# A change to a kernel

A Trainium2 kernel in raw Bass. Each change is traced through the code before it is run; then its result is given, and at the end why.

## The inputs

From the reference program:

~~~python
kernel_name = 'mk_adj_resnorm_d2_adj_r2_4769e9'
~~~

The reference program's inputs, by name, type and shape:

~~~text
x: float32 [32, 256, 128]
adj: int32 [32, 256, 256]
L0_gnn_W: float32 [128, 128]
L0_gnn_b: float32 [128]
L0_gnn_a: float32 [64, 1]
L1_gnn_W1: float32 [64, 128]
L1_gnn_b1: float32 [64]
L1_gnn_g1: float32 [64]
L1_gnn_be1: float32 [64]
L1_gnn_W2: float32 [1, 64]
L1_gnn_b2: float32 [1]
L1_gnn_Wg: float32 [128, 128]
L1_gnn_bg: float32 [128]
L1_gnn_gg: float32 [128]
L1_gnn_beg: float32 [128]
L1_gnn_Wt: float32 [128, 256]
L1_gnn_bt: float32 [128]
~~~

## The kernel

This version passes the check below. Parts that the changes do not touch are left out, as marked.

~~~python
from contextlib import ExitStack
import concourse.bass as bass
from concourse import mybir
ALU = mybir.AluOpType
ACT = mybir.ActivationFunctionType
AX = mybir.AxisListType
F32 = mybir.dt.float32
I32 = mybir.dt.int32
P = 128
EPS = 1e-5
MASKED = -float(2 ** 53)
ABS_BITS = 0x7FFFFFFF
def gnn_pair_kernel(nc, x, adj, W0, b0, a0, W1, b1, g1, be1, W2, b2, Wg, bg, gg, beg, Wt, bt, out):
    B, N, C = x.shape
    O = W1.shape[0]
    DH = a0.shape[0] // 2
    H = C // DH
    NT = N // P
    TILES = B * NT
    HALF = N // 2
    RING = N + HALF
    GI = 16
    CH = GI * HALF
    BANK = 512
    CHUNKS = N // GI
    PAIRS = CHUNKS // 2
    ND = 4
    HC = CH // 2
    KEPT_EVEN = (3, 7)
    REDONE = [k for k in range(PAIRS) if k not in KEPT_EVEN]
    KEPT = [(k, tp) for k in range(PAIRS) for tp in range(2) if tp or k in KEPT_EVEN]
    NK, NR, KB = len(KEPT), len(REDONE), 5
    ACT_ODD = (3,)
    MASK_AT = 6
    EVENS, ODDS, SQUARES = 0, B * PAIRS + 1, 2 * B * PAIRS + 1
    WIN = 2 * (PAIRS - 1)
    assert NK % KB == 0 and NR % 2 == 0
    assert N == 2 * P and C == P and 2 * O == P and CHUNKS == 16 and HC == 2 * BANK
    scratch = nc.dram_tensor("ring_scores", (B, N * HALF), F32)
    kept = nc.dram_tensor("kept_h", (B, NK, P, HC), F32)
    with ExitStack() as ctx:
# ... lines 42 to 45 left out
        def sem(name):
            return ctx.enter_context(nc.semaphore(name))
        rows = sb("rows", [P, TILES, C])
        ring = sb("ring", [P, B * RING])
        yt = sb("yt", [P, B * N])
        diff = sb("diff", [P, ND, CH])
# ... lines 52 to 54 left out
        w1t = sb("w1t", [P, O])
        w0v = sb("w0v", [P, C + H])
        wgt = sb("wgt", [P, P])
        wtt = sb("wtt", [P, 3, P])
        par = sb("par", [P, 64])
# ... lines 60 to 68 left out
        btb = sb("btb", [P, C])
# ... lines 70 to 72 left out
        pt = ring[:, 8192:8192 + NT * H * N].rearrange("p (t h n) -> p t h n", t=NT, h=H)
        xi = [diff[:, 0, q * 256:(q + 1) * 256].rearrange("p (t c) -> p t c", t=NT) for q in range(2)]
        xit = [diff[:, 0, 512 + q * 256:512 + (q + 1) * 256] for q in range(2)]
        hval = [diff[:, 0, 1024 + q * 256:1280 + q * 256].rearrange("p (t c) -> p t c", t=NT) for q in range(2)]
        sums = diff[:, 1, 0:2 * N]
        attn = diff[:, 1, 768:768 + N]
        rden = diff[:, 1, 560:560 + NT * H]
        first_of_head = diff[:, 1, 576:576 + H]
        ones = diff[:, 1, 512:544]
# ... lines 82 to 87 stand in the diff
        sring = sb("sring", [P, BANK])
        prob = sb("prob", [P, NT, N])
        probt = sb("probt", [P, NT, N])
        agg = sb("agg", [P, NT, C])
# ... lines 92 to 101 stand in the diff
        hp = ps[1][:, 0:NT * (C + H)].rearrange("p (t n) -> p t n", t=NT)
        outp = ps[1][:, 512:768]
        denp = ps[1][:, 768:1024]
        rowp = ps[1][:, 512:768]
        denr = ps[1][:, 768:768 + NT * H]
        ptp = [ps[2], ps[3]]
        hps = ps
        srp = ps[2][:, 0:BANK]
        scp = ps[2][:, BANK:2 * BANK]
        ppt = ps[3][:, 0:BANK]
        agp = ps[3][:, BANK:BANK + 256]
        yp = ps[3][:, BANK + 256:2 * BANK]
        w_loaded = sem("w_loaded")
        ident_zero = sem("ident_zero")
# ... lines 116 to 122 stand in the diff
        v_ready = sem("v_ready")
        v_copied = sem("v_copied")
        cb_ready = sem("cb_ready")
        cb_copied = sem("cb_copied")
        b0b_loaded = sem("b0b_loaded")
        xi_loaded = [sem(f"xi_loaded_{q}") for q in range(2)]
        adj_loaded = [sem(f"adj_loaded_{q}") for q in range(2)]
# ... lines 130 to 133 left out
        hp_ready = sem("hp_ready")
        hval_ready = sem("hval_ready")
        ei_read = sem("ei_read")
# ... lines 137 to 178 left out
        par_loaded = sem("par_loaded")
# ... lines 180 to 183 left out
        b_h = sem("b_h")
        b_copy = sem("b_copy")
        b_kept = sem("b_kept")
        sr_ready = sem("sr_ready")
# ... lines 188 to 205 left out
        y_copied = sem("y_copied")
# ... lines 207 to 215 left out
        xs_ready = sem("xs_ready")
        xs_ready_act = sem("xs_ready_act")
        o_ready = sem("o_ready")
        r_ready = sem("r_ready")
# ... lines 220 to 226 left out
        def ring_ap(off, dims):
            return bass.AP(ring, off, [[B * RING, P]] + dims)
        def pair_windows(b, j):
            k, tp = j // 2, j % 2
            base = b * RING + HALF * tp + 8 * k
            step = HALF // 2
            xj = ring_ap(base + 1, [[step, 2], [1, 8], [1, HALF]])
            xi_ = ring_ap(base, [[step, 2], [1, 8], [0, HALF]])
            return xj, xi_
        def odds_before(b, k):
            return b * (PAIRS - len(ACT_ODD)) + k - sum(a < k for a in ACT_ODD)
# ... lines 238 to 241 left out
        def _(sp):
            rows_in = x.rearrange("b n c -> (b n) c").rearrange("(t p) c -> p t c", p=P)
            def load_l0(b, q):
                if not isinstance(b, int) or b >= 2:
                    sp.wait_ge(xit_ready, b - 1)
                    sp.wait_ge(em_ready, 2 * b - 2)
                sp.dma_start(xi[q], x[b, :, :].rearrange("(t p) c -> p t c", p=P)).then_inc(xi_loaded[q], 16)
                sp.dma_start(adjt[:, q, :].rearrange("p (t n) -> p t n", t=NT),
                             adj[b, :, :].rearrange("(t p) n -> p t n", p=P)).then_inc(adj_loaded[q], 16)
            load_l0(0, 0)
            load_l0(1, 1)
# ... lines 253 to 258 stand in the diff
            def keep(b, i):
                sp.wait_ge(kept_copied, b * NK + i + 1)
                sp.dma_start(kept[b, i, :, :], tokeep[i % KB]).then_inc(kept_stored[i % KB], 16)
            with sp.Fori(0, B) as b:
                for i in range(NK):
                    keep(b, i)
            for q in range(KB):
                sp.wait_ge(kept_stored[q], 16 * B * NK // KB)
            sp.wait_ge(params_ready, 1)
            def load_kept(b, i, free):
                if not free:
                    ago, last = (0, i - KB) if i >= KB else (1, i - KB + NK)
                    sp.wait_ge(sr_ready, (b - ago) * PAIRS + KEPT[last][0] + 1)
                sp.dma_start(keptb[i % KB], kept[b, i, :, :]).then_inc(kept_loaded[i % KB], 16)
            def load_adj2(b, first):
                if not first:
                    sp.wait_ge(sc_masked, b)
                sp.dma_start(adjt[:, 0, :].rearrange("p (t n) -> p t n", t=NT),
                             adj[b, :, :].rearrange("(t p) n -> p t n", p=P)).then_inc(adj2_loaded, 16)
            def store_scores(b):
                sp.wait_ge(sr_copied, b + 1)
                for t in range(4):
                    sp.dma_start(scratch[b, t * (N // 4) * HALF:(t + 1) * (N // 4) * HALF].rearrange("(p n) -> p n", p=16),
                                 sring[32 * t:32 * t + 16, :]).then_inc(sr_stored, 16)
            def load_blocks(b, first):
                sp.wait_ge(sr_stored, 64 * (b + 1))
                if not first:
                    sp.wait_ge(sc_ready, b)
                else:
                    sp.wait_ge(ub_zero, 1)
                base = b * (N * HALF)
                for n, (off, width) in enumerate([(0, P - 1), (P - 1, P), (P * (HALF - 1) + N - 1, P),
                                                  (P * (HALF - 1) + P - 1, P)]):
                    dst = ub[:, n, P - width:P]
                    sp.dma_start(dst, bass.AP(scratch, base + off, [[HALF - 1, P], [1, width]])).then_inc(u_loaded, 16)
            def graph(b, lead=False, first=False):
                for k in range(PAIRS):
# ... lines 296 to 307 left out
            with sp.Fori(2, B) as b:
# ... lines 309 to 312 left out
            def store(g, q):
                sp.wait_ge(on_ready, g + 1)
                sp.wait_ge(on_ready_act, g + 1)
                sp.dma_start(out.rearrange("b n c -> (b n) c")[bass.ds(g * 4 * P, 4 * P), :].rearrange("(t p) c -> p t c", p=P),
                             onorm[q].rearrange("p (t c) -> p t c", t=4)).then_inc(out_stored[q], 16)
            with sp.Fori(0, TILES // 4 - 3, 4) as g:
                for q in range(4):
                    store(g + q, q)
            for q in range(4):
                sp.wait_ge(out_stored[q], 4 * (TILES // 4))
        @block.gpsimd
        def _(pool):
            nc.gpsimd.memset(ident[:, :], 0.0).then_inc(ident_zero, 1)
# ... lines 326 to 331 stand in the diff
                last = nc.gpsimd.affine_select(out=band[:, n, :], in_=band[:, n, :], compare_op=ALU.is_ge, fill=0.0,
                                               base=base, pattern=[[step, P]], channel_multiplier=cm)
            last.then_inc(band_ready, 1)
            nc.gpsimd.memset(ub[:, :, :], 0.0).then_inc(ub_zero, 1)
            nc.gpsimd.memset(first_of_head, 0.0).then_inc(pick_zero, 1)
            pool.wait_ge(pick_zero, 1)
            nc.gpsimd.affine_select(out=first_of_head, in_=first_of_head, compare_op=ALU.not_equal, fill=1.0, base=0,
                                    pattern=[[-DH, H]], channel_multiplier=1).then_inc(pick_ready, 1)
            def mask_blocks(b):
                pool.wait_ge(u_loaded, 64 * (b + 1))
                nc.gpsimd.tensor_tensor(ub[:, :, :], ub[:, :, :], band[:, :, :], ALU.mult).then_inc(u_masked, 1)
# ... lines 343 to 379 stand in the diff
            def exps(b, q, t, first=False):
                if t == 0:
                    act.wait_ge(bias_ready, b + 1)
                    if not first:
                        act.wait_ge(pt_ready, 2 * b - 2)
                for h in range(H):
                    c = slice(t * 1024 + h * N, t * 1024 + (h + 1) * N)
                    nc.scalar.activation(ex[q][:, c], em[q][:, c], ACT.Exp, bias=l0s[q][:, 4, t, h:h + 1])
                    last = nc.scalar.activation(em[q][:, c], em[q][:, c], ACT.Exp, scale=0.2,
                                                bias=l0s[q][:, 5, t, h:h + 1])
                last.then_inc(exp_done, 1)
            def copy_weights(b, t, first=False):
# ... lines 392 to 394 left out
                nc.scalar.activation(pt[:, :, :, t * P:(t + 1) * P],
                                     ptp[t][:, :].rearrange("p (j h n) -> p j h n", j=NT, h=H),
# ... lines 397 to 417 left out
            with act.Fori(2, B - 3, 2) as b:
# ... lines 419 to 426 left out
            def to_ring(g, q):
                act.wait_ge(ln_tr, g + 1)
                src = ps[q][:, 0:BANK].rearrange("p (b n) -> p b n", b=2)
# ... lines 430 to 432 left out
            with act.Fori(0, TILES // 4 - 1, 2) as g:
                to_ring(g, 0)
                to_ring(g + 1, 1)
            def column(n):
                return bass.AP(yt, n, [[B * N, P], [1, 1]])
            def absolute(b, j):
                act.wait_ge(sub_done, b * CHUNKS + j + 1)
                buf = diff[:, j % ND, :]
                if j % 2 == 0:
                    nc.scalar.activation(buf, buf, ACT.Abs, accum_out=column(EVENS + b * PAIRS + j // 2)).then_inc(abs_even, 1)
                else:
                    nc.scalar.activation(buf, buf, ACT.Abs).then_inc(abs_odd_act, 1)
            def keep_h(b, k, tp, first):
# ... lines 446 to 449 left out
                if tp:
                    nc.scalar.activation(tokeep[i % KB], src, ACT.Identity,
                                         accum_out=column(ODDS + b * PAIRS + k)).then_inc(kept_copied, 1)
                else:
                    nc.scalar.activation(tokeep[i % KB], src, ACT.Copy).then_inc(kept_copied, 1)
            def sum_h(b, k, tp, first=False):
# ... lines 456 to 461 left out
                nc.scalar.activation(h, h, ACT.Square, bias=par[:, 53:54],
                                     accum_out=column(SQUARES + 2 * (b * PAIRS + k) + tp)).then_inc(odd_done if tp else even_done, 1)
            def graph_sums(b, first=False):
                for k in range(PAIRS):
# ... lines 466 to 472 left out
            with act.Fori(1, B) as b:
                graph_sums(b)
            act.wait_ge(st_small, 11)
            nc.scalar.activation(par[:, 36:37], par[:, 35:36], ACT.Sqrt).then_inc(st_act, 1)
            act.wait_ge(st_small, 15)
            nc.scalar.activation(par[:, 41:42], par[:, 39:40], ACT.Abs).then_inc(st_act, 1)
# ... lines 479 to 481 left out
            def evacuate(b, k, lead=False):
                n, r = b * PAIRS + k, REDONE.index(k)
                act.wait_ge(b_h, b * NR + r + 1)
                if not (lead and k < 2):
                    act.wait_ge(sr_ready, n - 1)
                nc.scalar.activation(hcopy[:, r % 2, :], hps[r % 2][:, :], ACT.Copy)
                nc.scalar.activation(habs[:, 2 * (k % 2), :], hps[r % 2][:, :], ACT.Abs, scale=par[:, 38:39],
                                     bias=par[:, 39:40]).then_inc(b_copy, 1)
            def kept_absolutes(b, k, lead=False):
                n = b * PAIRS + k
                if not (lead and k < 2):
                    act.wait_ge(sr_ready, n - 1)
                for i, (pair_, tp) in enumerate(KEPT):
                    if pair_ == k:
                        act.wait_ge(kept_loaded[i % KB], 16 * (NK // KB) * b + 16 * (i // KB) + 16)
                        nc.scalar.activation(habs[:, 2 * (k % 2) + tp, :], keptb[i % KB], ACT.Abs, scale=par[:, 38:39],
                                             bias=par[:, 39:40]).then_inc(b_kept, 1)
            def take_scores(b, first):
                act.wait_ge(sr_ready, PAIRS * (b + 1))
# ... lines 501 to 515 left out
            def y_out(b):
                act.wait_ge(y_ready, b + 1)
                nc.scalar.activation(bass.AP(yt, b * N, [[B * N, P], [1, N]]), yp, ACT.Identity,
                                     bias=par[:, 5:6]).then_inc(y_copied, 1)
            def graph(b, lead=False, first=False, last=False):
                for k in range(PAIRS):
                    if k in REDONE:
                        evacuate(b, k, lead)
                    if k < PAIRS - 1:
# ... lines 525 to 541 left out
            with act.Fori(2, B - 1) as b:
# ... lines 543 to 546 left out
            aggt_out(B - 2)
            y_out(B - 2)
            exponentials(B - 1)
            probs_out(B - 1)
            aggt_out(B - 1)
            y_out(B - 1)
            act.wait_ge(d_small, 2)
            nc.scalar.activation(small[:, 10:11], small[:, 9:10], ACT.Sqrt).then_inc(d_sqrt, 1)
# ... lines 555 to 573 stand in the diff
            def norm_out(g, q, first=False):
                if not first:
                    act.wait_ge(out_stored[q], 4 * (g - q))
                for t in (2, 3):
                    last = nc.scalar.activation(onorm[q][:, t * C:(t + 1) * C],
                                                bass.AP(rows, (g * 4 + t) * C, [[TILES * C, P], [1, C]]), ACT.Identity,
                                                scale=bass.AP(rstd, g * 4 + t, [[TILES, P], [1, 1]]),
                                                bias=bass.AP(row_stat, (g * 4 + t) * 6, [[TILES * 6, P], [1, 1]]))
# ... lines 582 to 584 left out
            with act.Fori(4, TILES // 4 - 3, 4) as g:
# ... lines 586 to 588 left out
        def _(pe):
            pe.wait_ge(ident_done, 1)
            pe.wait_ge(w_loaded, 64)
            tw = ps[0]
            nc.tensor.transpose(tw[:, 0:P], w0raw, ident[:, :])
            nc.tensor.transpose(tw[:, P:P + O], wraw[0:O, 0, :], ident[0:O, 0:O])
            nc.tensor.transpose(tw[:, 2 * P:3 * P], wraw[:, 1, :], ident[:, :])
# ... lines 596 to 602 stand in the diff
            nc.tensor.matmul(ps[1][:, 512:512 + H], vjb[:, 0, :], ablk[:, H:2 * H], start=False, stop=True).then_inc(cb_ready, 1)
            pe.wait_ge(v_copied, 1)
            def turn_x(b, q, first=False):
                pe.wait_ge(xi_loaded[q], 8 * (b - q) + 16)
                if not first:
                    pe.wait_ge(ei_read, b)
                    pe.wait_ge(hval_ready, b)
# ... lines 610 to 612 left out
            def project_x(b, q, first=False):
                pe.wait_ge(xit_copied, b + 1)
                for t in range(NT):
                    last = nc.tensor.matmul(hp[:, t, :], xit[q][:, t * P:(t + 1) * P], w0v[:, :], start=True, stop=True)
                last.then_inc(hp_ready, 1)
                if not first:
                    pe.wait_ge(em_ready, 2 * b)
                for h in range(H):
                    last = nc.tensor.matmul(ejp[:, h, :], vjb[:, h, :], xit[q], start=True, stop=True)
                last.then_inc(ej_ready, 1)
            def transpose_weights(b, q, t, first=False):
# ... lines 624 to 626 left out
                for jt in range(NT):
                    for h in range(H):
# ... lines 629 to 632 left out
            def weighted_sums(b, q, first=False):
# ... lines 634 to 639 left out
                for dst, values in ((outp, True), (denp, False)):
                    for jt in range(NT):
                        for h in range(H):
                            w = hval[q][:, jt, h * DH:(h + 1) * DH] if values else ones
                            last = nc.tensor.matmul(dst[h * DH:(h + 1) * DH, :], w, pt[:, jt, h, :],
                                                    start=(jt == 0), stop=(jt == NT - 1))
                last.then_inc(out_ready, 1)
            def sums_to_rows(b):
# ... lines 648 to 650 left out
                for t in range(NT):
                    last = nc.tensor.matmul(denr[:, t * H:(t + 1) * H], sums[:, N + t * P:N + (t + 1) * P], first_of_head,
# ... lines 653 to 673 left out
            with pe.Fori(2, B - 3, 2) as b:
# ... lines 675 to 681 left out
            def transpose_rows(g, q, first=False):
# ... lines 683 to 685 left out
                for t in range(4):
                    last = nc.tensor.transpose(ps[q][:, t * P:(t + 1) * P], onorm[q][:, t * P:(t + 1) * P], ident[:, :])
# ... lines 688 to 690 left out
            with pe.Fori(2, TILES // 4 - 1, 2) as g:
# ... lines 692 to 694 left out
            def project(j, buf):
                for m in range(4):
                    half, bank = m % 2, m // 2
                    last = nc.tensor.matmul(hps[buf][half * O:(half + 1) * O, bank * BANK:(bank + 1) * BANK],
                                            w1t[:, :], diff[:, j % ND, m * BANK:(m + 1) * BANK], start=True, stop=True)
                return last
            def stat_chunk(b, j, first=False):
                m, k = b * PAIRS + j // 2, j // 2
# ... lines 703 to 712 left out
            nc.tensor.matmul(ps[3][:, 0:1], agg[:, 1, :], par[:, 52:53], start=True, stop=True).then_inc(shift_half, 1)
# ... lines 714 to 716 left out
            with pe.Fori(1, B) as b:
# ... lines 718 to 722 left out
            nc.tensor.matmul(ps[2][:, 0:1], diag[:, :], par[:, 48:49], start=True, stop=False)
            nc.tensor.matmul(ps[2][:, 0:1], agg[:, 1, :], par[:, 20:21], start=False, stop=True).then_inc(st_pe, 1)
            pe.wait_ge(st_small, 7)
            nc.tensor.matmul(ps[2][:, 512:514], diag[:, :], par[:, 28:30], start=True, stop=True).then_inc(st_pe, 1)
            pe.wait_ge(st_small, 18)
            nc.tensor.matmul(ps[2][:, 0:2], agg[0:O, 0, :], par[0:O, 42:44], start=True, stop=True).then_inc(st_pe, 1)
            pe.wait_ge(params_ready, 1)
            def score_products(k):
                for w in (wlin, wabs):
                    for t in range(4):
# ... lines 733 to 738 left out
                        last = nc.tensor.matmul(srp[32 * t:32 * t + 32, :], w[:, WIN - 2 * k:WIN - 2 * k + 32],
                                                src[:, (t % 2) * BANK:(t % 2 + 1) * BANK],
                                                start=(k == 0 and w is wlin), stop=(k == PAIRS - 1 and w is wabs),
                                                skip_group_check=True)
                last.then_inc(sr_ready, 1)
            def pair(b, k, lead=False):
                if k in REDONE:
                    r = REDONE.index(k)
                    pe.wait_ge(b_abs, b * NR + r + 1)
                    if not (lead and r < 2):
                        pe.wait_ge(b_copy, b * NR + r - 1)
                    project(r % 2, r % 2).then_inc(b_h, 1)
                if k or not lead:
                    pe.wait_ge(b_copy, b * NR + sum(r < k for r in REDONE))
# ... lines 753 to 755 left out
                    score_products((k - 1) % PAIRS)
            def scores(b):
# ... lines 758 to 760 left out
                for n, m in enumerate((0, 2, 1, 3)):
# ... lines 762 to 774 left out
            def aggregate(b):
                pe.wait_ge(probt_copied, b + 1)
                for t in range(NT):
                    for jt in range(NT):
                        last = nc.tensor.matmul(agp[:, t * C:(t + 1) * C], probt[:, jt, t * P:(t + 1) * P],
                                                bass.AP(rows, (NT * b + jt) * C, [[TILES * C, P], [1, C]]),
# ... lines 781 to 790 left out
            def graph(b, lead=False, first=False):
                for k in range(PAIRS):
# ... lines 793 to 806 left out
            with pe.Fori(2, B) as b:
                graph(b)
            pe.wait_ge(b_copy, B * NR)
            pe.wait_ge(b_kept, B * NK)
            score_products(PAIRS - 1)
            transpose_probs(B - 2)
            aggregate(B - 2)
            transpose_agg(B - 2)
            second_projection(B - 2)
            scores(B - 1)
            transpose_probs(B - 1)
            aggregate(B - 1)
# ... lines 819 to 852 stand in the diff
            v.tensor_copy(w0tr, tw[:, 0:P]).then_inc(w_copied, 1)
            v.tensor_copy(w1t[:, :], tw[:, P:P + O])
            v.tensor_copy(wgt[:, :], tw[:, 2 * P:3 * P])
            v.tensor_copy(wtt[:, 0, :], tw[:, 3 * P:4 * P])
            v.tensor_scalar(wtt[:, 1, :], tw[:, 4 * P:5 * P], 0.505, None, ALU.mult)
            v.tensor_scalar(wtt[:, 2, :], tw[:, 4 * P:5 * P], 0.495, None, ALU.mult)
            v.tensor_copy(w0v[:, 0:C], w0raw)
            dve.wait_ge(v_ready, 1)
            dve.wait_ge(cb_ready, 1)
            v.tensor_copy(w0v[:, C:C + H], ps[1][:, 0:H])
            v.tensor_copy(vjb, bass.AP(ps[1], H, [[2 * BANK, P], [1, H], [0, P]]))
            v.tensor_copy(biasrow[:, C:C + H], ps[1][:, 512:512 + H])
            dve.wait_ge(b0b_loaded, 16)
            v.tensor_copy(biasrow[:, 0:C], b0b).then_inc(v_copied, 1)
            dve.wait_ge(v_copied, 1)
            def bcast(ap, dims):
                return bass.AP(ap.tensor, ap.offset, [list(ap.ap[0])] + dims)
# ... lines 870 to 873 left out
            def masked_ej(b, q, first=False):
# ... lines 875 to 877 left out
                if not first:
                    dve.wait_ge(pmax_done, 2 * b - 2)
                for t in range(NT):
                    v.tensor_tensor(em[q][:, t * 1024:(t + 1) * 1024].rearrange("p (h n) -> p h n", h=H), ejp,
                                    bcast(mneg[:, t * N:(t + 1) * N], [[0, H], [1, N]]), ALU.add).then_inc(em_ready, 1)
            def values(b, q, first=False):
                dve.wait_ge(hp_ready, b + 1)
# ... lines 885 to 890 stand in the diff
                v.tensor_tensor(ex[q][:, c], ex[q][:, c], em[q][:, c], ALU.max).then_inc(pmax_done, 1)
            def maxima(b, q, first=False):
                k = l0s[q]
                for t in range(NT):
# ... lines 895 to 903 stand in the diff
                dve.wait_ge(l0_small, 4 * b + 1)
                v.scalar_tensor_tensor(out=k[:, 3], in0=k[:, 2], scalar=0.2, in1=k[:, 2], op0=ALU.mult,
                                       op1=ALU.max).then_inc(l0_small, 1)
                dve.wait_ge(l0_small, 4 * b + 2)
                v.tensor_tensor(k[:, 6], k[:, 2], k[:, 3], ALU.subtract).then_inc(l0_small, 1)
                v.scalar_tensor_tensor(out=k[:, 7], in0=k[:, 2], scalar=0.2, in1=k[:, 3], op0=ALU.mult,
                                       op1=ALU.subtract).then_inc(l0_small, 1)
# ... lines 911 to 914 left out
                v.scalar_tensor_tensor(out=k[:, 5], in0=k[:, 1], scalar=-0.2, in1=k[:, 7], op0=ALU.mult,
                                       op1=ALU.add).then_inc(bias_ready, 1)
            def add_rows(b):
# ... lines 918 to 920 left out
                v.tensor_tensor(attn.rearrange("p (h d) -> p h d", d=DH), rowp.rearrange("p (h d) -> p h d", d=DH),
                                bcast(rden, [[1, NT * H], [0, DH]]), ALU.mult).then_inc(attn_ready, 1)
                dve.wait_ge(attn_ready, b + 1)
                both = bass.AP(rows, NT * C * b, [[TILES * C, P], [1, NT * C]])
                v.tensor_tensor(both, both, attn, ALU.add).then_inc(row_ready, 1)
            def row_statistics(b):
                dve.wait_ge(row_ready, b + 1)
                for t in range(NT):
                    v.bn_stats(bass.AP(row_stat, (NT * b + t) * 6, [[TILES * 6, P], [1, 6]]),
                               bass.AP(rows, (NT * b + t) * C, [[TILES * C, P], [1, C]])).then_inc(row_stats, 1)
            def attend(b, q, start=False, end=False):
                if not (start and b == 0):
                    weights(b - 1, 1 - q, 1)
                if not start:
                    add_rows(b - 2)
                if not end:
                    mask(b + 1, 1 - q)
                    masked_ej(b + 1, 1 - q, start and b == 0)
# ... lines 939 to 951 stand in the diff
            with dve.Fori(2, B - 3, 2) as b:
                attend(b, 0)
                attend(b + 1, 1)
            attend(B - 2, 0)
            attend(B - 1, 1, end=True)
            weights(B - 1, 1, 1)
            for b in (B - 2, B - 1):
                add_rows(b)
                row_statistics(b)
            def row_moments(base, done, ready):
                me, mo = row_stat[:, :, 1], row_stat[:, :, 4]
                ve, vo = row_stat[:, :, 2], row_stat[:, :, 5]
                v.tensor_tensor(mu[:, :], me, mo, ALU.add).then_inc(done, 1)
                v.tensor_tensor(rstd[:, :], ve, vo, ALU.add).then_inc(done, 1)
                v.tensor_tensor(me, me, mo, ALU.subtract).then_inc(done, 1)
                dve.wait_ge(done, base + 3)
                v.tensor_tensor(me, me, me, ALU.mult).then_inc(done, 1)
                v.tensor_scalar(rstd[:, :], rstd[:, :], 1.0 / C, EPS, ALU.mult, ALU.add).then_inc(done, 1)
                v.tensor_scalar(mu[:, :], mu[:, :], 0.5, None, ALU.mult).then_inc(done, 1)
                dve.wait_ge(done, base + 6)
                v.scalar_tensor_tensor(out=rstd[:, :], in0=me, scalar=0.25, in1=rstd[:, :], op0=ALU.mult,
                                       op1=ALU.add).then_inc(ready, 1)
# ... lines 974 to 978 left out
            def norm_rows(g, q, first=False):
                if not first:
                    dve.wait_ge(ln_tr, g - 1)
                for t in range(4):
                    last = v.tensor_scalar(onorm[q][:, t * C:(t + 1) * C], bass.AP(rows, (g * 4 + t) * C, [[TILES * C, P], [1, C]]),
                                           bass.AP(mu, g * 4 + t, [[TILES, P], [1, 1]]),
                                           bass.AP(rstd, g * 4 + t, [[TILES, P], [1, 1]]), ALU.subtract, ALU.mult)
                last.then_inc(ln_row, 1)
                dve.wait_ge(ln_row, g + 1)
                v.tensor_scalar(bass.AP(rows, g * 4 * C, [[TILES * C, P], [1, 4 * C]]), onorm[q], 1.0, None,
# ... lines 989 to 991 left out
            with dve.Fori(2, TILES // 4 - 1, 2) as g:
# ... lines 993 to 997 left out
            def subtract(b, j):
                xj, xi_ = pair_windows(b, j)
                v.tensor_tensor(chunk4(diff[:, j % ND, :]), xj, xi_, ALU.subtract).then_inc(sub_done, 1)
            def subtract_half(j):
                off = j * (B // 2) * RING
                v.tensor_tensor(diff[:, j % ND, :].rearrange("p (g i) -> p g i", i=HALF),
                                ring_ap(off + HALF, [[RING, B // 2], [1, HALF]]),
                                ring_ap(off, [[RING, B // 2], [1, HALF]]), ALU.subtract).then_inc(sub_done, 1)
            def absolute_odd(b, j):
                dve.wait_ge(sub_done, b * CHUNKS + j + 1)
                bits = diff[:, j % ND, :].bitcast(I32)
                v.tensor_scalar(bits, bits, ABS_BITS, None, ALU.bitwise_and).then_inc(abs_odd, 1)
            half_stat = prob[:, 0, 0:24].rearrange("p (n s) -> p n s", s=6)
            def half_statistics(j):
                dve.wait_ge(h_ready, B * CHUNKS + j + 1)
                for bank in range(2):
                    last = v.bn_stats(half_stat[:, 2 * j + bank, :], hps[j][:, bank * BANK:(bank + 1) * BANK])
                last.then_inc(half_done, 1)
            def graph_stats(b, first=False, last=False):
                for k in range(PAIRS):
# ... lines 1018 to 1028 left out
            for half in range(2):
                v.tensor_copy(agg[:, 1, half * O:(half + 1) * O], w1t[:, :])
# ... lines 1031 to 1034 left out
            v.tensor_scalar(par[:, 52:53], yt[:, EVENS:EVENS + 1], -1.0 / CH, None, ALU.mult).then_inc(shift_sum, 1)
            dve.wait_ge(shift_half, 1)
            v.tensor_copy(par[:, 53:54], ps[3][:, 0:1]).then_inc(shift_ready, 1)
            graph_stats(0, first=True)
            with dve.Fori(1, B - 1) as b:
# ... lines 1040 to 1044 left out
            dve.wait_ge(odd_done, B * PAIRS)
            dve.wait_ge(even_done, B * PAIRS)
            col = [par[:, i:i + 1] for i in range(64)]
# ... lines 1048 to 1053 left out
            v.tensor_reduce(col[20], yt[:, EVENS:EVENS + B * PAIRS], AX.X, ALU.add)
            v.tensor_reduce(col[48], yt[:, ODDS:ODDS + B * PAIRS], AX.X, ALU.add)
            v.tensor_reduce(col[49], yt[:, SQUARES:SQUARES + 2 * B * PAIRS], AX.X, ALU.add).then_inc(done, 1)
            for half in range(2):
                v.tensor_copy(diag[0:O, half * O:(half + 1) * O], ident[0:O, 0:O])
                v.tensor_copy(diag[O:P, half * O:(half + 1) * O], ident[O:P, O:P])
            v.bn_aggr(par[:, 22:24], prob[:, 0, 0:24])
# ... lines 1061 to 1066 left out
            v.tensor_tensor(col[25], col[24], col[53], ALU.add)
# ... lines 1068 to 1073 left out
            v.scalar_tensor_tensor(out=col[30], in0=col[25], scalar=-0.5 * pairs, in1=col[49], op0=ALU.mult, op1=ALU.add)
            v.tensor_tensor(col[31], col[27], col[23], ALU.add).then_inc(done, 1)
            at(6)
            v.scalar_tensor_tensor(out=col[28], in0=col[31], scalar=-n128, in1=col[30], op0=ALU.mult,
                                   op1=ALU.add).then_inc(done, 1)
            dve.wait_ge(st_pe, 2)
            v.tensor_tensor(col[32], col[24], col[24], ALU.mult)
            v.scalar_tensor_tensor(out=col[33], in0=col[24], scalar=-float(B * N), in1=ps[2][:, 513:514], op0=ALU.mult,
                                   op1=ALU.add).then_inc(done, 1)
            at(8)
            v.tensor_scalar(col[33], col[33], 1.0 / NF, None, ALU.mult)
            v.tensor_scalar(col[34], ps[2][:, 512:513], 2.0 / NF, EPS, ALU.mult, ALU.add).then_inc(done, 1)
            at(9)
            v.scalar_tensor_tensor(out=col[34], in0=col[32], scalar=float(B * N) / NF, in1=col[34], op0=ALU.mult,
                                   op1=ALU.add)
            v.tensor_tensor(col[21], col[33], col[33], ALU.mult)
            v.tensor_tensor(col[37], col[33], col[24], ALU.add).then_inc(done, 1)
            at(10)
            v.tensor_tensor(col[35], col[34], col[21], ALU.subtract).then_inc(done, 1)
            dve.wait_ge(par_loaded, 16 * 13)
            v.tensor_tensor(col[37], col[37], col[0], ALU.add)
# ... lines 1095 to 1102 left out
            v.tensor_tensor(col[39], col[40], col[2], ALU.add).then_inc(done, 1)
            v.tensor_scalar(col[44], col[3], 0.505, None, ALU.mult)
            v.tensor_scalar(col[45], col[3], 0.495, None, ALU.mult)
            v.tensor_copy(agg[0:O, 0, :], bass.AP(par, 3, [[64, O], [0, P]])).then_inc(done, 1)
            at(16)
            dve.wait_ge(wz_ready, 2)
            v.tensor_tensor(wlin[0:O, WIN:WIN + 1], col[44][0:O], col[38][0:O], ALU.mult)
            v.tensor_tensor(wlin[O:P, WIN + 1:WIN + 2], col[44][O:P], col[38][O:P], ALU.mult)
            v.tensor_copy(wabs[0:O, WIN:WIN + 1], col[45][0:O])
            v.tensor_copy(wabs[O:P, WIN + 1:WIN + 2], col[45][O:P])
# ... lines 1113 to 1116 left out
            v.tensor_tensor(col[46], ps[2][:, 0:1], col[4], ALU.add)
# ... lines 1118 to 1121 left out
            def differences(b, r):
                xj, xi_ = pair_windows(b, 2 * REDONE[r])
                v.tensor_tensor(chunk4(diff[:, r % 2, :]), xj, xi_, ALU.subtract).then_inc(b_sub, 1)
            def absolutes(b, r):
                dve.wait_ge(b_sub, b * NR + r + 1)
                bits = diff[:, r % 2, :].bitcast(I32)
# ... lines 1128 to 1132 left out
            def masked(b):
# ... lines 1134 to 1136 left out
                v.scalar_tensor_tensor(out=prob[:, :, :].rearrange("p t n -> p (t n)"), in0=scp, scalar=col[46], in1=mneg,
                                       op0=ALU.add, op1=ALU.add).then_inc(sc_masked, 1)
# ... lines 1139 to 1142 left out
            def normalise_agg(b):
# ... lines 1144 to 1147 left out
                for t in range(NT):
                    last = v.tensor_scalar(agg[:, t, :], agp[:, t * C:(t + 1) * C], small[:, 6 + t:7 + t], None, ALU.mult)
                last.then_inc(agg_copied, 1)
            def y_statistics(b):
                dve.wait_ge(y_copied, b + 1)
                v.bn_stats(bass.AP(row_stat, b * 6, [[TILES * 6, P], [1, 6]]),
                           bass.AP(yt, b * N, [[B * N, P], [1, N]])).then_inc(y_stats, 1)
                both = bass.AP(rows, NT * C * b, [[TILES * C, P], [C, NT], [1, C]])
                v.tensor_tensor(both, both, bass.AP(btb, 0, [[C, P], [0, NT], [1, C]]), ALU.add).then_inc(bt_added, 1)
            def graph_scores(b, lead=False, first=False, last=False):
                for k in range(PAIRS):
                    if k in REDONE:
                        r = REDONE.index(k)
                        dve.wait_ge(b_h, b * NR + r + 1)
                        if r < NR - 2:
                            differences(b, r + 2)
                            absolutes(b, r + 2)
                        elif not last:
                            differences(b + 1, r + 2 - NR)
                            absolutes(b + 1, r + 2 - NR)
# ... lines 1168 to 1181 left out
            with dve.Fori(2, B - 1) as b:
# ... lines 1183 to 1193 left out
            v.tensor_scalar(small[:, 9:10], small[:, 17:18], EPS, None, ALU.add).then_inc(d_small, 1)
# ... lines 1195 to 1197 left out
            v.tensor_tensor(small[:, 12:13], small[:, 11:12], par[:, 6:7], ALU.mult).then_inc(d_small, 1)
            dve.wait_ge(d_small, 4)
            v.tensor_tensor(small[:, 14:15], small[:, 16:17], small[:, 12:13], ALU.mult).then_inc(d_small, 1)
            dve.wait_ge(d_small, 5)
            v.tensor_tensor(small[:, 13:14], par[:, 7:8], small[:, 14:15], ALU.subtract).then_inc(d_par, 1)
            dve.wait_ge(bt_added, B)
            def residual(g, q):
# ... lines 1205 to 1218 stand in the diff
            v.reciprocal(rstd[:, :], rstd[:, :]).then_inc(d_lnready, 1)
            dve.wait_ge(d_lnready, 1)
            v.scalar_tensor_tensor(out=row_stat[:, :, 0], in0=mu[:, :], scalar=-1.0, in1=rstd[:, :], op0=ALU.mult,
                                   op1=ALU.mult).then_inc(d_lnready, 1)
            def norm_out(g, q, first=False):
                if not first:
                    dve.wait_ge(out_stored[q], 4 * (g - q))
                for t in range(2):
                    last = v.tensor_scalar(onorm[q][:, t * C:(t + 1) * C], bass.AP(rows, (g * 4 + t) * C, [[TILES * C, P], [1, C]]),
                                           bass.AP(mu, g * 4 + t, [[TILES, P], [1, 1]]),
                                           bass.AP(rstd, g * 4 + t, [[TILES, P], [1, 1]]), ALU.subtract, ALU.mult)
# ... lines 1230 to 1232 left out
            with dve.Fori(4, TILES // 4 - 3, 4) as g:
# ... lines 1234 to 1253 left out
~~~

## The check

Each version is built for the chip and then run in the instruction-level simulator with its race detector on. The run must end, and the outputs must be finite and agree with the reference within bounds. A version can fail by a data race, a semaphore race, a deadlock, NaN or inf, wrong values, a read of memory that it has not written, or a refusal by the build. The simulator fills memory that was never written with NaN and refuses most reads of bytes that still belong to an earlier tile. The race detector takes semaphore waits and drains, with what follows from them, as order. Queue order serves between TensorE's matmuls and transposes, except in the row-tile case below; on another engine it does not order a compute instruction's write after an earlier compute instruction's read, whatever the distance. It also counts as data races, when nothing orders them, two engines on one PSUM bank and 32-partition quadrant, reads included; two matmuls from different row tiles of one tiling mode into one bank and quadrant; and two Pool instructions in which different Q7 cores both read or both write the same 16 partitions, the cores being counted from each operand's start partition. A wait on an engine's compute instruction covers its earlier compute instructions. Most reads of SBUF or PSUM bytes last written under another tensor's name are refused, padding included.

## Change 1, to the kernel above

~~~diff
--- before.py
+++ after.py
@@ -82,6 +82,8 @@
         vjb = diff[:, 2, 0:H * P].rearrange("p (h n) -> p h n", h=H)
         w0raw, w0tr = diff[:, 2, 512:640], diff[:, 2, 640:768]
         ablk, b0col, b0b = diff[:, 2, 768:776], diff[:, 2, 776:777], diff[:, 2, 896:1024]
+        acols = diff[:, 2, 778:780]
+        head = diff[:, 2, 784:784 + H]
         biasrow = diff[:, 2, 1024:1024 + C + H]
         wraw = diff[:, 3, 0:512].rearrange("p (k n) -> p k n", k=4)
         l0s = [diff[:, 3, 512 + q * 64:576 + q * 64].rearrange("p (k t h) -> p k t h", k=8, t=NT) for q in range(2)]
@@ -92,10 +94,8 @@
         aggt = sb("aggt", [P, N])
         tokeep = [hcopy[:, q, :] for q in range(4)] + [habs[:, 0, :]]
         keptb = [diff[:, 2 + q // 2, q % 2 * HC:(q % 2 + 1) * HC] for q in range(4)] + [hcopy[:, 2, :]]
-        ys = [diff[:, q, 0:512] for q in range(2)]
-        yz = [diff[:, q, 512:1024] for q in range(2)]
-        xs = [diff[:, q, 1024:1536] for q in range(2)]
-        onorm = [diff[:, 2 + q % 2, q // 2 * 512:(q // 2 + 1) * 512] for q in range(4)]
+        slots = [diff[:, i // 4, i % 4 * BANK:(i % 4 + 1) * BANK] for i in range(16)]
+        yabs, yz, xs, onorm = slots[0:4], slots[4:8], slots[8:12], slots[12:16]
         ps = [pb(f"ps{i}", [P, 2 * BANK]) for i in range(4)]
         ejp = ps[0][:, :].rearrange("p (h n) -> p h n", h=H)
         xtp = ps[1][:, 0:256]
@@ -116,7 +116,9 @@
         ident_done = sem("ident_done")
         ones_ready = sem("ones_ready")
         rows_loaded = sem("rows_loaded")
-        ablk_zero = sem("ablk_zero")
+        head_one = sem("head_one")
+        head_ready = sem("head_ready")
+        ablk_ready = sem("ablk_ready")
         a_loaded = sem("a_loaded")
         wt_ready = sem("wt_ready")
         w_copied = sem("w_copied")
@@ -253,6 +255,16 @@
             for g in range(4):
                 part = slice(g * TILES // 4, (g + 1) * TILES // 4)
                 sp.dma_start(rows[:, part, :], rows_in[:, part, :]).then_inc(rows_loaded, 16)
+            sp.dma_start(btb[:, :], bt.rearrange("(a n) -> a n", a=1).to_broadcast([P, C])).then_inc(par_loaded, 16)
+            for col, v in enumerate([b1, g1, be1]):
+                for half in range(2):
+                    sp.dma_start(par[half * O:(half + 1) * O, col:col + 1],
+                                  v.rearrange("(n a) -> n a", a=1)).then_inc(par_loaded, 16)
+            for half in range(2):
+                sp.dma_start(par[half * O:(half + 1) * O, 3:4], W2.rearrange("a n -> n a")).then_inc(par_loaded, 16)
+            sp.dma_start(par[:, 4:5], b2.rearrange("(a n) -> a n", a=1).to_broadcast([P, 1])).then_inc(par_loaded, 16)
+            for col, v in ((5, bg), (6, gg), (7, beg)):
+                sp.dma_start(par[:, col:col + 1], v.rearrange("(n a) -> n a", a=1)).then_inc(par_loaded, 16)
             with sp.Fori(2, B - 1, 2) as b:
                 load_l0(b, 0)
                 load_l0(b + 1, 1)
@@ -326,6 +338,13 @@
             pool.wait_ge(ident_zero, 1)
             nc.gpsimd.affine_select(out=ident[:, :], in_=ident[:, :], compare_op=ALU.not_equal, fill=1.0, base=0,
                                     pattern=[[-1, P]], channel_multiplier=1).then_inc(ident_done, 1)
+            nc.gpsimd.memset(head, 1.0).then_inc(head_one, 1)
+            pool.wait_ge(head_one, 1)
+            nc.gpsimd.affine_select(out=head, in_=head, compare_op=ALU.is_ge, fill=0.0, base=0, pattern=[[-DH, H]],
+                                    channel_multiplier=1).then_inc(head_one, 1)
+            pool.wait_ge(head_one, 2)
+            nc.gpsimd.affine_select(out=head, in_=head, compare_op=ALU.is_ge, fill=0.0, base=DH - 1, pattern=[[DH, H]],
+                                    channel_multiplier=-1).then_inc(head_ready, 1)
             nc.gpsimd.memset(band[:, :, :], 1.0).then_inc(band_one, 1)
             pool.wait_ge(band_one, 1)
             for n, (base, cm, step) in enumerate([(-1, -1, 1), (0, 1, -1), (-1, 1, -1), (-1, -1, 1)]):
@@ -343,37 +362,27 @@
             with pool.Fori(0, B) as b:
                 mask_blocks(b)
             def x_part(g, q):
-                if not isinstance(g, int) or g >= 2:
-                    pool.wait_ge(o_ready, g - 1)
+                if not isinstance(g, int):
+                    pool.wait_ge(o_ready, g - 3)
                 nc.gpsimd.tensor_copy(xs[q].rearrange("p (b n) -> p b n", b=2),
                                       ring_ap(g * 2 * RING, [[RING, 2], [1, N]])).then_inc(xs_ready, 2)
-            pool.wait_ge(y_copied, B)
-            pool.wait_ge(b_h, B * NR)
+            pool.wait_ge(sr_ready, B * PAIRS)
             x_part(0, 0)
-            with pool.Fori(2, TILES // 4 - 1, 2) as g:
+            x_part(2, 2)
+            with pool.Fori(4, TILES // 4 - 3, 4) as g:
                 x_part(g, 0)
+                x_part(g + 2, 2)
         @block.scalar
         def _(act):
             act.dma_start(w0raw, W0).then_inc(w_loaded, 16)
             act.dma_start(wraw[0:O, 0, :], W1).then_inc(w_loaded, 16)
             act.dma_start(wraw[:, 1, :], Wg).then_inc(w_loaded, 16)
             act.dma_start(wraw[:, 2:4, :], Wt.rearrange("o (k c) -> o k c", k=2)).then_inc(w_loaded, 16)
-            act.wait_ge(ablk_zero, 1)
-            for h in range(H):
-                act.dma_start(ablk[DH * h:DH * (h + 1), h:h + 1], a0[0:DH, :]).then_inc(a_loaded, 16)
-                act.dma_start(ablk[DH * h:DH * (h + 1), H + h:H + h + 1], a0[DH:2 * DH, :]).then_inc(a_loaded, 16)
+            for k in range(2):
+                act.dma_start(acols[:, k:k + 1],
+                              bass.AP(a0.tensor, a0.offset + k * DH, [[0, H], [1, DH], [1, 1]])).then_inc(a_loaded, 16)
             act.dma_start(b0col, b0.rearrange("(n a) -> n a", a=1)).then_inc(a_loaded, 16)
             act.dma_start(b0b, b0.rearrange("(a n) -> a n", a=1).to_broadcast([P, C])).then_inc(b0b_loaded, 16)
-            act.dma_start(btb[:, :], bt.rearrange("(a n) -> a n", a=1).to_broadcast([P, C])).then_inc(par_loaded, 16)
-            for col, v in enumerate([b1, g1, be1]):
-                for half in range(2):
-                    act.dma_start(par[half * O:(half + 1) * O, col:col + 1],
-                                  v.rearrange("(n a) -> n a", a=1)).then_inc(par_loaded, 16)
-            for half in range(2):
-                act.dma_start(par[half * O:(half + 1) * O, 3:4], W2.rearrange("a n -> n a")).then_inc(par_loaded, 16)
-            act.dma_start(par[:, 4:5], b2.rearrange("(a n) -> a n", a=1).to_broadcast([P, 1])).then_inc(par_loaded, 16)
-            for col, v in ((5, bg), (6, gg), (7, beg)):
-                act.dma_start(par[:, col:col + 1], v.rearrange("(n a) -> n a", a=1)).then_inc(par_loaded, 16)
             def transposed_x(b, q):
                 act.wait_ge(xit_ready, b + 1)
                 nc.scalar.activation(xit[q], xtp, ACT.Copy).then_inc(xit_copied, 1)
@@ -555,19 +564,19 @@
             act.wait_ge(d_par, 1)
             def norm_y(g, q, first=False):
                 if not first:
-                    act.wait_ge(o_ready, g - 1)
-                for dst, func in ((yz, ACT.Identity), (ys, ACT.Abs)):
+                    act.wait_ge(o_ready, g - 3)
+                for dst, func in ((yz, ACT.Identity), (yabs, ACT.Abs)):
                     last = nc.scalar.activation(dst[q], bass.AP(yt, g * BANK, [[B * N, P], [1, BANK]]), func,
                                                 scale=small[:, 12:13], bias=small[:, 13:14])
                 last.then_inc(ys_z, 1)
-                if q == 1:
+                if q % 2:
                     nc.scalar.activation(xs[q].rearrange("p (b n) -> p b n", b=2),
                                          ring_ap(g * 2 * RING, [[RING, 2], [1, N]]), ACT.Copy).then_inc(xs_ready_act, 2)
-            norm_y(0, 0, True)
-            norm_y(1, 1, True)
-            with act.Fori(2, TILES // 4 - 1, 2) as g:
-                norm_y(g, 0)
-                norm_y(g + 1, 1)
+            for q in range(4):
+                norm_y(q, q, True)
+            with act.Fori(4, TILES // 4 - 3, 4) as g:
+                for q in range(4):
+                    norm_y(g + q, q)
             act.wait_ge(d_lnsq, 1)
             nc.scalar.activation(rstd[:, :], rstd[:, :], ACT.Sqrt).then_inc(d_lnsq, 1)
             act.wait_ge(d_lnready, 2)
@@ -596,7 +605,7 @@
             nc.tensor.transpose(tw[:, 3 * P:4 * P], wraw[:, 2, :], ident[:, :])
             nc.tensor.transpose(tw[:, 4 * P:5 * P], wraw[:, 3, :], ident[:, :]).then_inc(wt_ready, 1)
             pe.wait_ge(w_copied, 1)
-            pe.wait_ge(a_loaded, 16 * (2 * H + 1))
+            pe.wait_ge(ablk_ready, 1)
             nc.tensor.matmul(ps[1][:, 0:2 * H], w0tr, ablk, start=True, stop=True).then_inc(v_ready, 1)
             pe.wait_ge(cb_copied, 1)
             nc.tensor.matmul(ps[1][:, 512:512 + H], vjb[:, 0, :], ablk[:, 0:H], start=True, stop=False)
@@ -819,34 +828,34 @@
             transpose_agg(B - 1)
             second_projection(B - 1)
             def output(g, q, first=False):
-                if q == 0:
-                    pe.wait_ge(xs_ready, g + 1)
-                else:
-                    pe.wait_ge(xs_ready_act, g)
+                pe.wait_ge(xs_ready_act if q % 2 else xs_ready, g + 1)
                 pe.wait_ge(ys_z, g + 1)
                 if not first:
-                    pe.wait_ge(r_ready, g - 1)
+                    pe.wait_ge(r_ready, g - 3)
                 for t in range(4):
                     nc.tensor.matmul(ps[q][:, t * C:(t + 1) * C], xs[q][:, t * P:(t + 1) * P], wtt[:, 0, :],
                                      start=True, stop=False)
                     nc.tensor.matmul(ps[q][:, t * C:(t + 1) * C], yz[q][:, t * P:(t + 1) * P], wtt[:, 1, :],
                                      start=False, stop=False)
-                    last = nc.tensor.matmul(ps[q][:, t * C:(t + 1) * C], ys[q][:, t * P:(t + 1) * P], wtt[:, 2, :],
+                    last = nc.tensor.matmul(ps[q][:, t * C:(t + 1) * C], yabs[q][:, t * P:(t + 1) * P], wtt[:, 2, :],
                                             start=False, stop=True)
                 last.then_inc(o_ready, 1)
-            output(0, 0, True)
-            output(1, 1, True)
-            with pe.Fori(2, TILES // 4 - 1, 2) as g:
-                output(g, 0)
-                output(g + 1, 1)
+            for q in range(4):
+                output(q, q, True)
+            with pe.Fori(4, TILES // 4 - 3, 4) as g:
+                for q in range(4):
+                    output(g + q, q)
         @block.vector
         def _(dve):
             v = nc.vector
-            v.memset(ablk, 0.0).then_inc(ablk_zero, 1)
             v.memset(ones, 1.0).then_inc(ones_ready, 1)
             v.memset(wlin[:, :], 0.0).then_inc(wz_ready, 1)
             v.memset(wabs[:, :], 0.0).then_inc(wz_ready, 1)
-            dve.wait_ge(a_loaded, 16 * (2 * H + 1))
+            dve.wait_ge(a_loaded, 48)
+            dve.wait_ge(head_ready, 1)
+            for k in range(2):
+                last = v.tensor_scalar(ablk[:, k * H:(k + 1) * H], head, acols[:, k:k + 1], None, ALU.mult)
+            last.then_inc(ablk_ready, 1)
             v.tensor_copy(vjb[:, 0, :], bass.AP(b0col.tensor, b0col.offset, [list(b0col.ap[0]), [0, P]])).then_inc(cb_copied, 1)
             dve.wait_ge(wt_ready, 1)
             tw = ps[0]
@@ -885,6 +894,9 @@
                 if not first:
                     dve.wait_ge(out_ready, b - 1)
                 v.tensor_tensor(hval[q], hp[:, :, 0:C], bcast(biasrow, [[0, NT], [1, C]]), ALU.add).then_inc(hval_ready, 1)
+                k = l0s[q]
+                v.tensor_tensor(k[:, 0], hp[:, :, C:C + H], bcast(biasrow[:, C:C + H], [[0, NT], [1, H]]),
+                                ALU.add).then_inc(ei_read, 1)
             def weights(b, q, t):
                 dve.wait_ge(exp_done, 2 * b + t + 1)
                 c = slice(t * 1024, (t + 1) * 1024)
@@ -895,9 +907,8 @@
                     dve.wait_ge(em_ready, 2 * b + t + 1)
                     v.tensor_reduce(k[:, 1, t, :], em[q][:, t * 1024:(t + 1) * 1024].rearrange("p (h n) -> p h n", h=H),
                                     AX.X, ALU.max).then_inc(mj_ready, 1)
-                dve.wait_ge(hp_ready, b + 1)
-                v.tensor_tensor(k[:, 0], hp[:, :, C:C + H], bcast(biasrow[:, C:C + H], [[0, NT], [1, H]]),
-                                ALU.add).then_inc(ei_read, 1)
+                    if t == 0:
+                        values(b, q, first)
                 dve.wait_ge(mj_ready, 2 * b + 2)
                 dve.wait_ge(ei_read, b + 1)
                 v.tensor_tensor(k[:, 2], k[:, 0], k[:, 1], ALU.add).then_inc(l0_small, 1)
@@ -939,13 +950,11 @@
                 weights(b, q, 0)
                 if not end:
                     maxima(b + 1, 1 - q, start and b == 0)
-                    values(b + 1, 1 - q, start and b == 0)
                 if not start:
                     row_statistics(b - 2)
             mask(0, 0)
             masked_ej(0, 0, True)
             maxima(0, 0, True)
-            values(0, 0, True)
             attend(0, 0, start=True)
             attend(1, 1, start=True)
             dve.wait_ge(rows_loaded, 64)
@@ -1205,14 +1214,18 @@
                 dve.wait_ge(o_ready, g + 1)
                 dst = bass.AP(rows, g * 4 * C, [[TILES * C, P], [1, 4 * C]])
                 v.tensor_tensor(dst, ps[q][:, 0:BANK], dst, ALU.add).then_inc(r_ready, 1)
+            def output_statistics(g):
                 dve.wait_ge(r_ready, g + 1)
                 for t in range(4):
                     last = v.bn_stats(bass.AP(row_stat, (4 * g + t) * 6, [[TILES * 6, P], [1, 6]]),
                                       bass.AP(rows, (4 * g + t) * C, [[TILES * C, P], [1, C]]))
                 last.then_inc(o_stats, 1)
-            with dve.Fori(0, TILES // 4 - 1, 2) as g:
-                residual(g, 0)
-                residual(g + 1, 1)
+            with dve.Fori(0, TILES // 4 - 3, 4) as g:
+                for q in (0, 2):
+                    residual(g + q, q)
+                    residual(g + q + 1, q + 1)
+                    output_statistics(g + q)
+                    output_statistics(g + q + 1)
             dve.wait_ge(o_stats, TILES // 4)
             row_moments(6, ln_small, d_lnsq)
             dve.wait_ge(d_lnsq, 2)
~~~

### Trace

1. The hunks in order.
- Names: `acols` and `head` in `diff[:, 2]`. `ys/yz/xs/onorm` become `slots` over all four `diff` rows.
- Semaphores: `ablk_zero` goes; `head_one`, `head_ready` and `ablk_ready` come.
- SP: the parameter DMAs on `par_loaded` move here from ACT.
- Pool: builds `head`. `x_part` uses q 0 and 2, distance 4, after a new initial wait.
- ACT: two `acols` DMAs replace eight; `norm_y` goes four deep.
- PE: waits `ablk_ready`; `output` goes through `ps[0..3]`.
- DVE: forms `ablk`, moves `values` and `ei_read` inside `maxima`, splits the residual from its statistics.

2. Startup layout. `em` slices of 1024 = H*N give H=4 and DH=32. In `diff[:, 2]`, `ablk` is 768:776, `b0col` 776:777, `acols` 778:780, `head` 784:788, `b0b` 896:1024, `biasrow` 1024:1156. `w0tr` ends at 768. Nothing overlaps.

3. `head` values. The memset gives 1 and `head_one`=1. The first select keeps p-32h >= 0 and raises it to 2. Pool waits for 2, and the second keeps 31+32h-p >= 0. For h=1 the ones are p=32..63. Each in-place select follows a wait, so Q7 cores are ordered too. DVE waits `head_ready` 1 before it reads.

4. `acols` contents. Source `[[0, H], [1, DH], [1, 1]]` at offset k*32 names a0[k*32 + p%32] for p = 0..127. The destination is `[P, 1]`, the source `[4, 32, 1]`: both 128 elements, in the same order, and the DMA page allows a repeated source. Could the build refuse the unequal shapes? The printed lines show no such rule, and the Trainium skill does not say. A small risk remains. `ablk = head * acols` puts a0[0:32] under columns 0..3 and a0[32:64] under 4..7, on each head's partitions, as the eight DMAs did. Off-head entries are 0 times a finite value, and the product writes all eight columns, so no memset is needed.

5. Counts. `a_loaded` gets 2+1 DMAs, 48, and DVE waits 48 before using `acols` and `b0col`. PE waits `ablk_ready`, incremented by the later of the two products. `par_loaded` gets 1+6+2+1+3 = 13 DMAs; DVE waits 16*13. The DMAs moved queue only, and a wait for the full total does not depend on the queue.

6. `values` inside `maxima`. Could it read `hp` early? It waits `hp_ready` b+1. Could it block? In `attend(b)` it serves b+1 and needs `out_ready` >= b, the sums of b-1. Their last weights are computed by `weights(b - 1, 1 - q, 1)` at the top of the same attend. What now lies behind the wait is `bias_ready` for b+1, which frees `exps(b+1)`. A cycle would need ACT to run `exps(b+1)` before `copy_weights(b-1, 1)`; the ACT loop is left out, so this cannot be closed fully. The `pt_ready` wait 2b in `exps(b+1)` sits naturally after that copy.
For PE, `turn_x(b+2)` already needed both `hval_ready` and `ei_read`, so the joint position costs it nothing. At b=0, `first` skips `out_ready`; at b=2 the wait is 1, met by the sums of graph 0.

7. Hazards of the moved write to `k[:, 0]`. Its reader for b-2 is the sum into `k[:, 2]`, which increments `l0_small` and is waited for. Later readers precede `bias_ready`, then ACT's `exp_done`, which `weights` of b-2 waits for. The new reader still waits `ei_read` b+1. `hval` is rewritten only after `out_ready`.

8. `onorm` in the row phase. `norm_rows` uses q 0 and 1: now `diff[:, 3, 0:1024]`. It covers `wraw` (0:512), read by PE before `wt_ready`, and `l0s` (512:640). Is `l0s` still being read by ACT as bias? `weights(B-1, 1, 1)` waits `exp_done` 2B, which covers every biased exponential; DVE's own reads precede `bias_ready` and so that same count. Both are closed. The subsequent `subtract` into row 3 needs the ring, filled after `ln_tr`; the row formerly held `onorm[1]`, while `onorm[0]` leaves row 2.

9. Pool's first write to `xs[0]` and `xs[2]`, `diff[:, 2, 0:512]` and `1024:1536`. These bytes were `keptb[0]` and `keptb[1]`. Does `sr_ready` B*PAIRS cover their readers? The last `score_products` increments it after `b_kept` B*NK and `b_copy` B*NR, so the ACT absolutes are done and PE's product reads are covered. The DMA writes were waited for by ACT through `kept_loaded`. The dropped `y_copied` and `b_h` waits protected row 0, which Pool no longer writes. Pool only reads `ring` now.

10. ACT's first writes: `yz` row 1, `yabs` row 0, `xs[1]` and `xs[3]` row 2. ACT has waited `b_h` for the last projection, which follows `b_abs`, so PE and DVE are done with rows 0 and 1. `take_scores(B-1)` waited `sr_ready` 8B, which closes row 2.

11. PSUM of `output(2, 2)` and `output(3, 3)`, formerly `srp/scp` and `ppt/agp/yp`. PE waits `ys_z` 3 and 4. ACT increments these after `y_out(B-1)` and after `d_par`, which DVE raises after its statistics of the last y. All ACT and DVE reads of `ps[2]` and `ps[3]` are thus ordered, bank sharing included.

12. Tail counts. Pool adds 2 per part: after g=0 value 2 (need 1), after g=2 value 4 (need 3), after g=4 value 6 (need 5). ACT adds 2 at g=1 (need 2) and at g=3 reaches 4 (need 4). Reuse at g=4 waits `o_ready` 1, which is `output(0)`; `x_part(6, 2)` waits 3, `output(2)`. `output(4)` waits `r_ready` 1, the residual of 0. The last four groups end at TILES//4-1, the stride the store loop already uses.

13. DVE tail. Order is residual g, g+1, statistics g, g+1. Each statistic waits `r_ready` of its group and `o_stats` still totals TILES//4. PE needs only `r_ready`, raised before the statistics, so no cycle arises. Final `onorm` fills row 3, whose `keptb` readers finished before `sr_ready` 8B; it no longer shares bytes with `xs`.

14. Weighing. No certain fault was met. The riskiest new access is Pool's write into the old `keptb` bytes, closed by `pool.wait_ge(sr_ready, B * PAIRS)` with PE's `b_kept` wait before it. What remains open is the unequal DMA shapes and the unprinted ACT order around the moved `out_ready` wait. The forecast is a pass.

Verdict before the run: it passes the check (chance of passing: 80 in 100).

### Result

The version passed the check.

## Why change 1 passed

A near version failed with a data race:

~~~text
RaceCondition: Single-core race (core 0)
READ(diff) without proper synchronization with prior op WRITE(diff) which is Pool instruction #9, but this READ is only synchronized with Pool instructions through #8.
Prior Instruction I-479 :  PL TensorScalarAffineSelect wait:S[head_one]>=1 out=[dt.float32@diff_set+4880:[[8192, 128], [1, 4]]] in=[R[Pool_zero], dt.float32@diff_set+4880:[[8192, 128], [1, 4]]] base=0 pattern=[[-32, 4]] channel_multiplier=1 compare_op=AluOpType.is_ge fill_value=nan 
[cut]
~~~

From that version to this one:

~~~diff
--- before.py
+++ after.py
@@ -342,5 +342,6 @@
             pool.wait_ge(head_one, 1)
             nc.gpsimd.affine_select(out=head, in_=head, compare_op=ALU.is_ge, fill=0.0, base=0, pattern=[[-DH, H]],
-                                    channel_multiplier=1)
+                                    channel_multiplier=1).then_inc(head_one, 1)
+            pool.wait_ge(head_one, 2)
             nc.gpsimd.affine_select(out=head, in_=head, compare_op=ALU.is_ge, fill=0.0, base=DH - 1, pattern=[[DH, H]],
                                     channel_multiplier=-1).then_inc(head_ready, 1)
~~~

The most breakable place is the new `head` chain on Pool: a memset and two in-place selects over the same four columns, each reading what the one before wrote. `pool.wait_ge(head_one, 1)` orders the first select after the memset. `.then_inc(head_one, 1)` on that select, with `pool.wait_ge(head_one, 2)`, orders the second.

The near version lacks exactly that increment and wait. Its message names a write of `diff` by Pool instruction #9, the select with `channel_multiplier=1`, at element 4880 = 2*2048 + 784, which is `head`. The READ is ordered only through #8. The reader is cut off; likely it is the second select, because `head_ready` rises on that select and the wait on it covers Pool's earlier instructions for DVE. The deciding rule is the check's: waits give the order, and Pool queue position does not order this write before this read. The Trainium skill also says that completion of a Pool instruction does not hold back the next one.

The other large change, the four-deep output phase, holds through `pool.wait_ge(sr_ready, B * PAIRS)`, which follows PE's `b_kept` and `b_copy` waits, and through the `g - 3` reuse waits.

On a chip. No chip run of this version is shown, and a pass in the simulator leaves that open.

The trace in hindsight. The forecast was right. Step 3 decided it: it counted `head_one` to 2 and named the wait before the second select, the point the near version breaks. Step 13 is false where it says `onorm` "no longer shares bytes with `xs`": before the change `xs` was in rows 0 and 1 at 1024:1536 and `onorm` in rows 2 and 3 at 0:1024, so they never shared any. The pass settles for the build and simulator step 4's doubt about the `[4, 32, 1]` source and step 6's doubt about the moved `out_ready` wait. Step 6 rested on the left-out ACT loop; steps 7 and 11 also leaned on left-out lines, before `bias_ready` and before `d_par`.

To carry over. When a change adds a chain of in-place Pool instructions over the same bytes, check that a wait that covers the one before, or an explicit drain, stands ahead of each next one.
